# A change to a kernel

A Trainium2 kernel in raw Bass. Each change is traced through the code before it is run; then its result is given, and at the end why.

## The inputs

The reference program's inputs, by name, type and shape:

~~~text
x: float32 [8, 1024, 128]
adj: int32 [8, 1024, 1024]
L0_gnn_W: float32 [128, 128]
L0_gnn_a: float32 [256, 1]
L0_ffn_gamma: float32 [128]
L0_ffn_beta: float32 [128]
L0_ffn_Wr: float32 [128, 8]
L0_ffn_br: float32 [8]
L0_ffn_W1: float32 [8, 128, 256]
L0_ffn_b1: float32 [8, 256]
L0_ffn_W2: float32 [8, 256, 128]
L0_ffn_b2: float32 [8, 128]
L1_gnn_a0: float32 [128]
L1_gnn_a1: float32 [128]
L1_gnn_a2: float32 [128]
L1_gnn_a3: float32 [128]
L1_ffn_Wr: float32 [128, 8]
L1_ffn_br: float32 [8]
L1_ffn_W1: float32 [8, 128, 128]
L1_ffn_b1: float32 [8, 128]
L1_ffn_g1: float32 [8, 128]
L1_ffn_be1: float32 [8, 128]
L1_ffn_m1: float32 [8, 128]
L1_ffn_v1: float32 [8, 128]
L1_ffn_W2: float32 [8, 128, 128]
L1_ffn_b2: float32 [8, 128]
L1_ffn_g2: float32 [8, 128]
L1_ffn_be2: float32 [8, 128]
L1_ffn_m2: float32 [8, 128]
L1_ffn_v2: float32 [8, 128]
L1_ffn_Wo: float32 [8, 128, 128]
L1_ffn_bo: float32 [8, 128]
~~~

## The kernel

This version passes the check below. Parts that the changes do not touch are left out, as marked.

~~~python
from contextlib import ExitStack
from itertools import accumulate
import concourse.bass as bass
from concourse import mybir
F32 = mybir.dt.float32
BF16 = mybir.dt.bfloat16
I32 = mybir.dt.int32
ALU = mybir.AluOpType
ACT = mybir.ActivationFunctionType
AX_X = mybir.AxisListType.X
P = 128
HALF = 512
# ... lines 13 to 35 left out
def program(nc, x, adj, p, out):
    B, N, D = x.shape
    NT = N // P
    E = p["L0_ffn_W1"].shape[0]
# ... lines 40 to 42 left out
    with ExitStack() as whole:
        sems = []
        def sem(name):
            sems.append(name)
            return whole.enter_context(nc.semaphore(name))
        def sb(name, shape, dt=F32, ctx=whole):
            return ctx.enter_context(nc.sbuf_tensor(name, shape, dt))
# ... lines 50 to 59 left out
        WIDE = P + 2 + E
        Wg = sb("Wg", [P, WIDE])
# ... lines 62 to 102 left out
        for n, k in names:
# ... lines 104 to 106 left out
            elif k == 1:
                src = src.rearrange("(o h) -> o h", o=1)
            loads.append((prow[at[n]:at[n] + k, :], src))
        with ExitStack() as ctx:
# ... lines 111 to 148 left out
            def _(dve):
                dve.wait_ge(gat_loaded, 96)
                nc.vector.tensor_scalar(Wg[:, P + 2:WIDE], Wr0[:, :], gb[:, 0:1], None, ALU.mult).then_inc(gat_loaded, 1)
# ... lines 152 to 202 left out
        with ExitStack() as ctx:
# ... lines 204 to 215 left out
            H = tile("H", [P, 2, NT, WIDE])
# ... lines 217 to 226 left out
            m1, m2, k1, dd, ex, s1 = (tile(n, [P, NT]) for n in ("m1", "m2", "k1", "dd", "ex", "s1"))
            CH = tile("CH", [P, NT + 1, E], BF16)
            NEXT = tile("NEXT", [P, E])
            AT = tile("AT", [P, 2, NT])
            before = tile("before", [P, P], BF16)
            mine, upto = tile("mine", [P, E]), tile("upto", [P, E])
            ip, ik = tile("ip", [P, 1], I32), tile("ik", [P, NB], I32)
            rowno, kth, hot = tile("rowno", [P, 1]), tile("kth", [P, NB]), tile("hot", [P, NB])
            pf, ef, used, got, rel = (tile(n, [P, 1]) for n in ("pf", "ef", "used", "got", "rel"))
            ubf, below = tile("ubf", [P, 1], BF16), tile("below", [P, E], BF16)
            taken, rest = tile("taken", [P, 1]), tile("rest", [P, 1])
            within, upto_k = tile("within", [P, 2]), tile("upto_k", [1, 2])
            stored_by, until, UNTIL = tile("stored_by", [1, 2, NB + 1]), tile("until", [1, 2, 2]), tile("UNTIL", [1, 4], I32)
            pick8, full = tile("pick8", [P, E]), tile("full", [P, 1])
            jrow, dest = tile("jrow", [P, 1]), tile("dest", [P, 1])
            tail, koff, kspare = tile("tail", [1, E], I32), tile("koff", [1, NB]), tile("kspare", [1, NB])
            var, half, diff, prod = (tile(n, [P, 2 * E]) for n in ("bn_var", "bn_half", "bn_diff", "bn_prod"))
            lcol, lone = tile("lcol", [P, 1]), tile("lone", [1, 1])
            T = [ctx.enter_context(nc.psum_tensor(f"T{i}", [P, N], F32)) for i in range(2)]
            O = ctx.enter_context(nc.psum_tensor("O", [P, N], F32))
            M = [ctx.enter_context(nc.psum_tensor(f"M{i}", [P, HALF], F32)) for i in range(2)]
            F1T = M[1][:, :].bitcast(BF16)
            mv_ready, inv_ready, dstep, xg_ready, kept, looked, spread_ready, xr_ready = (sem("a_" + n) for n in (
                "mv_ready", "inv_ready", "dve_step", "xg_ready", "kept", "looked", "spread_ready", "xr_ready"))
            xnt_ps, xnt_ready, elt_ps, x_added = ([sem(f"a_{n}{h}") for h in range(2)] for n in (
                "xnt_ps", "xnt_ready", "elt_ps", "x_added"))
            h_ps, h_ready = ([sem(f"a_{n}{k}") for k in range(3)] for n in ("h_ps", "h_ready"))
            root_ready, g_ps, g_ready, f2_ready, f1t_ps, f1r_ready, nm_ready, t_ready, r4_ready, y_ready, pr_ready = (
                sem("a_" + n) for n in ("root_ready", "g_ps", "g_ready", "f2_ready", "f1t_ps", "f1r_ready", "nm_ready", "t_ready", "r4_ready",
                                        "y_ready", "pr_ready"))
            hs_ready, pv_done, ex_ready, el_ready = (sem("a_" + n) for n in ("hs_ready", "pv_done", "ex_ready", "el_ready"))
            (lg_ps, lg_read, dd_ready, share_ready, ch_ready, rk_ps, rk_read, at_ready, cstep, masks, table_step,
             tail_ready, tails, zero_ready, before_ready) = (sem("b_" + n) for n in (
                 "lg_ps", "lg_read", "dd_ready", "share_ready", "ch_ready", "rk_ps", "rk_read", "at_ready", "const_step",
                 "masks", "table_step", "tail_ready", "tails", "zero_ready",
                 "before_ready"))
# ... lines 263 to 268 stand in the diff
            def part(name):
                return NMW[:, ends[name] - sizes[name]:ends[name]]
            XB = part("XB").rearrange("p (k t d) -> p k t d", k=3, t=4)
            XT, W1E, W2E, B1E, RS0 = (part(n).rearrange("p (k n) -> p k n", k=2) for n in ("XT", "W1E", "W2E", "B1E", "RS"))
            ST0, MV0 = (part(n).rearrange("p (t n) -> p t n", t=NT) for n in ("ST", "MV"))
            assert ends["RS"] <= HELD and RING * BLOCK == HELD and HC * BLOCK == N
            YB = NMW[:, HELD:2 * HELD].rearrange("p (k t d) -> p k t d", k=RING, t=4)
            GE = R4[:, :, :].rearrange("p q (c n) -> p q c n", c=HC)
            bN, bU, bY = ([t[:, h * HALF:(h + 1) * HALF] for h in range(2)] for t in (T[0], T[1], O))
            XP = [m[:, :] for m in M]
            turned, xt_ready, w1_ready, w2_ready, u_ready, ge_ready, out_ready, yb_ready = (sem("bb_" + n) for n in (
                "turned", "xt_ready", "w1_ready", "w2_ready", "u_ready", "g_ready", "y_ready", "yb_ready"))
            xb_loaded = [sem(f"bb_xb_loaded{q}") for q in range(3)]
            x0_step, x0_done = sem("bb_x0_step"), sem("bb_x0_done")
            X0_MEANS, X0_ROOT, X0_NORM, X0_TURNED, X0_READ = 1, 3, 5, 7, 9
            JOIN, NORM, TURN, LATE, ROWS_STEP = 27, 33, 35, 17, 2 * E + 1
            OTHERS, ROWS_FROM = RING + 1, RING + 1
            assert HC == 2 and NB == 39 and NT == 8 and ROWS_FROM + E < 18 and EARLY + 16 - 4 <= 24 < JOIN and RING + E // 2 == EARLY == RING + 4
            block = ctx.enter_context(nc.Block())
            THIRD = [(0, 3), (3, 6), (6, 8)]
            MH = [M[0], M[1], M[0]]
            def rows(b, t):
                return X[:, (b * NT + t) * P:(b * NT + t + 1) * P]
            @block.sync
            def _(sp):
                def load(b):
                    for t in range(NT):
                        sp.wait_ge(nm_ready, (b - 1) * NT + t + 1)
                        sp.wait_ge(looked, (b - 1) * NT // 2 + t // 2 + 1)
                        sp.dma_start(ADJ[:, t, :], adj[b, t * P:(t + 1) * P, :]).then_inc(adj_loaded[t], 16)
                def load_x(b, loaded):
                    sp.dma_start(X[:, b * N:(b + 1) * N].rearrange("p (t d) -> p t d", t=NT),
                                 x[b].rearrange("(t p) d -> p t d", p=P)).then_inc(loaded, 16)
                def keep(b):
                    sp.wait_ge(nm_ready, (b + 1) * NT)
                    if b >= 1:
# ... lines 305 to 354 left out
                def late(n):
# ... lines 356 to 362 left out
                    elif w == 3:
                        sp.dma_start(mask0[:, e * HALF:(e + 2) * HALF], kept_masks[0, :, e * HALF:(e + 2) * HALF]
                                     ).then_inc(late_loaded, 16)
                sp.wait_ge(t_ready, LAST * NT)
                sp.wait_ge(table_step, TAKEN)
                for k in range(NB):
# ... lines 369 to 375 left out
                    elif EARLY <= k < EARLY + 4:
                        for j in (2 * k - EARLY - RING, 2 * k - EARLY - RING + 1):
                            store(j)
                    elif k >= EARLY + 4:
# ... lines 380 to 385 left out
            def _(pool):
# ... lines 387 to 396 left out
                def keep_logits(b):
                    for k in range(3):
                        pool.wait_ge(h_ready[k], b + 1)
                    if b >= 3:
                        pool.wait_ge(lg_read, b - 2)
                    g_.tensor_copy(XG[:, b % 3, :, :], H[:, b % 2, :, P + 2:WIDE]).then_inc(xg_ready, 1)
                def root_r(b):
                    pool.wait_ge(spread_ready, b + 1)
                    g_.tensor_tensor(ROOT_R[:, b % 2, :], SPREAD_R[:, b % 2, :], half8, ALU.pow).then_inc(root_ready, 1)
                def norm_r(b):
                    pool.wait_ge(root_ready, b + 1)
                    if b >= 2:
                        pool.wait_ge(sent[b % 2], b // 2 * EACH)
                    for t in range(NT):
                        i = g_.tensor_scalar(XR[b % 2][:, t * P:(t + 1) * P], rows(b, t), LESS_R[:, b % 2, t:t + 1],
                                            ROOT_R[:, b % 2, t:t + 1], ALU.add, ALU.mult)
                    i.then_inc(xr_ready, 1)
                def send(b, kts):
                    for kt in kts:
                        if kt == 0:
                            pool.wait_ge(xr_ready, b + 1)
                            pool.wait_ge(at_ready, b + 1)
                        t = kt % NT
                        g_.indirect_dma_start(sorted_x, bass.IndirectOffsetOnAxis(ap=AT_I[b % 2][:, kt:kt + 1], axis=0),
                                             XR[b % 2][:, t * P:(t + 1) * P], None).then_inc(sent[b % 2], 16)
                g_.memset(EL[:, 0:P], 1.0 / P).then_inc(g_ready, 1)
                root(0)
                g_.memset(zero[:, :], 0.0).then_inc(zero_ready, 1)
                g_.memset(half[:, :], -0.5).then_inc(half_ready, 1)
                g_.affine_select(out=before[:, :], in_=ones[:, :], compare_op=ALU.is_gt, fill=0.0, base=0,
                                pattern=[[1, P]], channel_multiplier=-1).then_inc(before_ready, 1)
                op(g_.iota, ip[:, :], [[0, 1]], base=0, channel_multiplier=1)
                op(g_.iota, ik[:, :], [[1, NB]], base=0, channel_multiplier=0)
                g_.tensor_copy(pf[:, :], ip[:, :]).then_inc(masks, 1)
                g_.tensor_copy(kth[:, :], ik[:, :]).then_inc(masks, 1)
                keep_logits(0)
# ... lines 433 to 440 stand in the diff
                    elif sending >= 0:
                        pool.wait_ge(t_ready, g + 1)
                        k = (c - 1) % NT
                        send(sending, (2 * k, 2 * k + 1))
                    if c == 2 and b + 2 < B:
                        root(b + 2)
                    if c == 4 and b < LAST:
                        keep_logits(b + 1)
                    if c == 5 and b >= 1:
                        root_r(b - 1)
                        norm_r(b - 1)
                    if c == 7 and b == 1:
                        pool.wait_ge(half_ready, 1)
                        pool.wait_ge(var_ready, 2)
                        g_.tensor_tensor(var[:, :], var[:, :], half[:, :], ALU.pow).then_inc(half_ready, 1)
                def send_pair(b, k):
                    send(b, (2 * k, 2 * k + 1))
                def gather(b, t):
                    for k in range(2):
                        col = b * 2 * NT + k * NT + t
                        g_.indirect_dma_start((y0, y1)[b][:, k * NT + t, :], None, sorted_y,
                                             bass.IndirectOffsetOnAxis(ap=ROW_I[:, col:col + 1], axis=0)).then_inc(early, 16)
                send_pair(LAST - 1, 0)
                send_pair(LAST - 1, 1)
                root_r(LAST)
                norm_r(LAST)
                for k in range(2, NT):
                    send_pair(LAST - 1, k)
                for k in range(NT):
                    send_pair(LAST, k)
                pool.wait_ge(table_step, UNTIL_READY)
                for q in range(2):
                    stored = pool.value_load(UNTIL[0:1, q:q + 1], min_val=16 * EARLY // 2, max_val=16 * ((NB + 1 - q) // 2))
                    hold(pool, yb_stored[q], stored)
                pool.wait_ge(x0_step, ROWS_STEP)
                for t in range(NT):
                    pool.wait_ge(turned, 18 + t)
                    gather(0, t)
                pool.wait_ge(x0_done, X0_MEANS)
                g_.tensor_tensor(RS0[:, 0, :], MV0[:, :, 1], eps8, ALU.add).then_inc(x0_done, 1)
                pool.wait_ge(x0_done, X0_MEANS + 1)
                g_.tensor_tensor(RS0[:, 1, :], RS0[:, 0, :], half8, ALU.pow).then_inc(x0_done, 1)
                for q in range(2):
                    stored = pool.value_load(UNTIL[0:1, 2 + q:3 + q], min_val=16 * EARLY // 2, max_val=16 * ((NB + 1 - q) // 2))
                    hold(pool, yb_stored[q], stored)
                pool.wait_ge(early, 16 * 2 * NT)
                for t in range(NT):
                    if 34 + t <= NB:
                        pool.wait_ge(turned, 34 + t)
                    gather(1, t)
            @block.tensor
            def _(pe):
                def turn_x(b, h):
                    if b < 3:
                        pe.wait_ge((x_first, x_second, x_third)[b], 16)
                    elif b == 3:
                        pe.wait_ge(x_rest, 16 * (B - 3))
# ... lines 498 to 504 stand in the diff
                        if b == 3:
                            pe.wait_ge(pcol_step, 2)
                    for t in range(4 * h, 4 * h + 4):
                        i = pe.transpose(M[h][:, t % 4 * P:(t % 4 + 1) * P], rows(b, t), ident[:, :])
                    i.then_inc(xnt_ps[h], 1)
                def project(b, k):
                    pe.wait_ge(xnt_ready[k > 0], b + 1)
                    if k == 0:
                        pe.wait_ge(xnt_ready[1], b + 1)
                    elif k == 2:
                        pe.wait_ge(h_ready[0], b + 1)
                    first, end = THIRD[k]
                    for t in range(first, end):
                        i = pe.matmul(MH[k][:, (t - first) * WIDE:(t - first + 1) * WIDE], XNT[:, t * P:(t + 1) * P], Wg[:, :],
                                      start=True, stop=True)
                    i.then_inc(h_ps[k], 1)
                def turn_f1(b):
                    pe.wait_ge(f2_ready, b + 1)
                    if b >= 2:
                        pe.wait_ge(x_added[1], b - 1)
                    for t in range(NT):
                        i = pe.transpose(F1T[0:3, t * P:(t + 1) * P], F3[:, t, :], identb[:, :])
                    i.then_inc(f1t_ps, 1)
                def turn_el(b, h):
                    pe.wait_ge(el_ready, 2 * b + h + 1)
                    if h == 0 and b + 2 < B:
                        pe.wait_ge(h_ready[2], b + 3)
                    elif h == 0:
# ... lines 533 to 538 stand in the diff
                        i = pe.transpose(M[h][:, t % 4 * P:(t % 4 + 1) * P], EL[:, t * P:(t + 1) * P], ident[:, :])
                    i.then_inc(elt_ps[h], 1)
                def route(b, tiles):
                    pe.wait_ge(x_added[0], b + 1)
                    for t in tiles:
                        i = pe.matmul(M[0][:, t * E:(t + 1) * E], EL[:, t * P:(t + 1) * P], Wg[:, P + 2:WIDE], start=True, stop=True)
# ... lines 545 to 552 stand in the diff
                        i = pe.matmul(RK[:, (t + 1) * E:(NT + 1) * E].rearrange("p (l e) -> p l e", e=E), ones[:, :],
                                      CH[:, t:t + 1, :].to_broadcast([P, later, E]), start=False, stop=(t == NT - 1))
                    i.then_inc(rk_ps, 1)
                def logits(g):
                    b, c = g // NT, g % NT
                    if c == 0:
                        pe.wait_ge(f1r_ready, b + 1)
                    if g >= 2:
                        pe.wait_ge(y_ready, g - 1)
                    t = T[g % 2]
                    for h in range(2):
                        for r in range(4 * h, 4 * h + 4):
                            if c == 0:
                                pe.wait_ge(nm_ready, b * NT + r + 1)
                            pe.matmul(t[:, r * P:(r + 1) * P], NM[:, b % 2, r, c * P:(c + 1) * P],
                                      identb[:, :], start=(r % 4 == 0), stop=False)
                        i = pe.matmul(t[:, h * HALF:(h + 1) * HALF], ones[:, :], F1R[:, b % 2, h * HALF:(h + 1) * HALF],
                                      start=False, stop=True)
                    i.then_inc(t_ready, 1)
                def attend(g, halves=(0, 1)):
                    b, c = g // NT, g % NT
                    pe.wait_ge(hs_ready, g + 1)
                    for h in halves:
                        if c == 0:
                            if b >= 1:
                                pe.wait_ge(el_ready, 2 * b - 1 + h)
                            pe.matmul(O[:, h * HALF:(h + 1) * HALF], ones[:, :], one_row[:, :], start=True, stop=False)
                        pe.matmul(O[:, h * HALF:(h + 1) * HALF], HS[:, g % 3, :], Y[:, g % 4, h * HALF:(h + 1) * HALF],
                                  start=False, stop=(c == NT - 1)).then_inc(pv_done, 1)
                pe.wait_ge(g_ready, 2)
                pe.matmul(T[0][:, 0:WIDE], EL[:, 0:P], Wg[:, :], start=True, stop=True)
                pe.matmul(T[0][:, WIDE:WIDE + E], EL[:, P:2 * P], Wr0[:, :], start=True, stop=True).then_inc(g_ps, 1)
                for h in range(2):
                    turn_x(0, h)
                pe.wait_ge(g_ready, 3)
                for k in range(3):
                    project(0, k)
                turn_f1(0)
                for g in range(G):
                    b, c = g // NT, g % NT
                    logits(g)
                    if c == 1 and b < LAST:
                        for h in range(2):
                            turn_x(b + 1, h)
                    if c == 2 and b < LAST:
                        for k in range(2):
# ... lines 599 to 604 stand in the diff
                    if c == 5 and b >= 1:
                        route(b - 1, range(0, 4))
                    if c == 6 and b < LAST:
                        turn_f1(b + 1)
                    if c == 7 and b == 1:
                        pe.wait_ge(f1r_ready, 3)
                        pe.wait_ge(par_loaded, 16 * len(loads))
# ... lines 612 to 619 stand in the diff
                        pe.matmul(M[1][:, 0:1], before[:, :], ubf[:, :], start=True, stop=True).then_inc(table_step, 1)
                    if b == LAST and c == 2:
                        pe.wait_ge(table_step, 3)
                        pe.matmul(M[0][0:1, 0:EARLY], rel[:, :], hot[:, 0:EARLY], start=True, stop=True)
                        pe.matmul(M[0][0:1, EARLY:2 * EARLY], ef[:, :], hot[:, 0:EARLY], start=True, stop=True
                                  ).then_inc(table_step, 1)
                    if c == 5 and b >= 1:
                        route(b - 1, range(4, NT))
                TB, TC, PL = M[0][:, 0:1 + E], M[1][:, 0:5 * NB + 2], M[1][:, HALF // 2:HALF // 2 + P]
                def turn(k):
                    pe.wait_ge(xb_loaded[k % 3], 16 * (k // 3 + 1))
                    if k < 2:
                        pe.wait_ge(y_ready, G - 1)
                    for t in range(4):
                        j = pe.transpose(bN[k % 2][:, t * P:(t + 1) * P], XB[:, k % 3, t, :], ident[:, :])
                    j.then_inc(turned, 1)
                def result(k):
                    q = k % 2
                    pe.wait_ge(ge_ready, 2 * k + 2)
                    pe.wait_ge(w2_ready, k + 1)
                    if k >= 2:
                        pe.wait_ge(yb_ready, k - 1)
                    else:
                        pe.wait_ge(el_ready, 2 * B)
                    for c in range(HC):
                        for t in range(4):
                            j = pe.matmul(bY[q][:, t * P:(t + 1) * P], GE[:, q, c, t * P:(t + 1) * P], W2E[:, q, c * P:(c + 1) * P],
                                          start=(c == 0 and t == 0), stop=(c == HC - 1 and t == 3))
                    j.then_inc(out_ready, 1)
                def work(k):
                    q = k % 2
                    pe.wait_ge(xt_ready, k + 1)
                    pe.wait_ge(w1_ready, k + 1)
                    if k == 0:
                        pe.wait_ge(y_ready, G)
# ... lines 655 to 685 left out
                rank(LAST - 1)
                for k in range(NB):
# ... lines 688 to 698 left out
                    if k == 3:
                        rank(LAST)
# ... lines 701 to 708 left out
            def _(act):
                def copy_xnt(b, h):
# ... lines 711 to 713 left out
                    nc.scalar.copy(XNT[:, h * HALF:(h + 1) * HALF], M[h][:, :]).then_inc(xnt_ready[h], 1)
                def copy_h(b, k):
# ... lines 716 to 720 left out
                    nc.scalar.copy(H[:, b % 2, first:end, :].rearrange("p t d -> p (t d)"), MH[k][:, 0:(end - first) * WIDE]
                                   ).then_inc(h_ready[k], 1)
                def relu(g):
                    b, c = g // NT, g % NT
                    act.wait_ge(t_ready, g + 1)
# ... lines 726 to 844 left out
            def _(dve):
# ... lines 846 to 852 left out
                def convert(b, t):
                    dve.wait_ge(adj_loaded[t], 16 * (b + 1))
                    if t == 0 and b >= 2:
                        dve.wait_ge(t_ready, (b - 1) * NT)
# ... lines 857 to 881 left out
                def parts(b):
                    for k in range(3):
                        dve.wait_ge(h_ready[k], b + 1)
# ... lines 885 to 897 left out
                def copy_f1(b):
                    dve.wait_ge(f1t_ps, b + 1)
                    if b >= 2:
                        dve.wait_ge(t_ready, (b - 1) * NT)
# ... lines 902 to 916 left out
                def elu(b):
                    for h in range(2):
                        dve.wait_ge(ex_ready, 2 * b + h + 1)
                        el = EL[:, h * HALF:(h + 1) * HALF]
                        v.scalar_tensor_tensor(out=el, in0=el, scalar=1.0, in1=O[:, h * HALF:(h + 1) * HALF], op0=ALU.min,
                                               op1=ALU.max).then_inc(el_ready, 1)
                def add(b):
                    for h in range(2):
                        dve.wait_ge(elt_ps[h], b + 1)
                        xb = X[:, b * N + h * HALF:b * N + (h + 1) * HALF]
                        v.scalar_tensor_tensor(out=xb, in0=M[h][:, :], scalar=-1.0, in1=xb, op0=ALU.add,
                                               op1=ALU.add).then_inc(x_added[h], 1)
                def first_max(logits, top, onehot, number):
                    op(v.tensor_reduce, top[:, :], logits, AX_X, ALU.max)
                    op(v.tensor_tensor, Q[:, :, :], logits, wide(top[:, :]), ALU.is_equal)
                    op(v.tensor_tensor, Q[:, :, :], Q[:, :, :], order[:, :].unsqueeze(1).to_broadcast([P, NT, E]), ALU.mult)
                    op(v.tensor_reduce, k1[:, :], Q[:, :, :], AX_X, ALU.max)
                    v.tensor_copy(number, k1[:, :])
                    op(v.tensor_tensor, onehot, Q[:, :, :], wide(k1[:, :]), ALU.is_equal)
                def choose_first(b):
                    dve.wait_ge(lg_ps, b + 1)
                    dve.wait_ge(xg_ready, b + 1)
                    v.tensor_tensor(LG[:, :, :], M[0][:, 0:NT * E].rearrange("p (t e) -> p t e", e=E), XG[:, b % 3, :, :], ALU.add
                                    ).then_inc(lg_read, 1)
                    dve.wait_ge(lg_read, b + 1)
                    dve.wait_ge(root_ready, b + 1)
                    op(v.tensor_tensor, LG[:, :, :], LG[:, :, :], wide(ROOT_R[:, b % 2, :]), ALU.mult)
                    op(v.tensor_tensor, LG[:, :, :], LG[:, :, :], br0[:, :].unsqueeze(1).to_broadcast([P, NT, E]), ALU.add)
                    first_max(LG[:, :, :], m1, OH1[:, :, :], CHOSEN[:, b * 2 * NT:b * 2 * NT + NT])
                def choose_second(b):
                    op(v.scalar_tensor_tensor, out=L2[:, :, :], in0=OH1[:, :, :], scalar=-1e30, in1=LG[:, :, :],
                       op0=ALU.mult, op1=ALU.add)
                    first_max(L2[:, :, :], m2, OH2[:, :, :], CHOSEN[:, b * 2 * NT + NT:(b + 1) * 2 * NT])
                    v.tensor_tensor(CH[:, 0:NT, :], OH1[:, :, :], OH2[:, :, :], ALU.add).then_inc(ch_ready, 1)
                    v.tensor_tensor(dd[:, :], m2[:, :], m1[:, :], ALU.subtract).then_inc(dd_ready, 1)
# ... lines 952 to 958 stand in the diff
                    dve.wait_ge(rk_read, b + 1)
                    for k, oh in enumerate((OH1, OH2)):
                        op(v.tensor_tensor, Q[:, :, :], SEAT[:, :, :], oh[:, :, :], ALU.mult)
                        op(v.tensor_reduce, AT[:, k, :], Q[:, :, :], AX_X, ALU.add)
                    v.tensor_copy(ROW[:, b * 2 * NT:(b + 1) * 2 * NT], AT[:, :, :].rearrange("p k t -> p (k t)"))
                    if b >= 2:
                        dve.wait_ge(sent[q], b // 2 * EACH)
                    v.tensor_copy(AT_I[q][:, :], AT[:, :, :].rearrange("p k t -> p (k t)")).then_inc(at_ready, 1)
                def shares(b):
                    dve.wait_ge(dd_ready, 2 * b + 2)
                    op(v.tensor_scalar, s1[:, :], ex[:, :], 1.0, None, ALU.add)
                    op(v.reciprocal, s1[:, :], s1[:, :])
                    v.tensor_copy(SHARE[:, b * 2 * NT:b * 2 * NT + NT], s1[:, :])
                    v.tensor_tensor(SHARE[:, b * 2 * NT + NT:(b + 1) * 2 * NT], ex[:, :], s1[:, :], ALU.mult
                                    ).then_inc(share_ready, 1)
                def block_rows():
                    dve.wait_ge(masks, 2)
                    op(v.tensor_reduce, mine[:, :], ident[:, :].rearrange("p (j e) -> p e j", e=E), AX_X, ALU.add)
                    op(v.tensor_tensor, pick8[:, :], mine[:, :], order[:, :], ALU.mult)
                    op(v.tensor_reduce, got[:, :], pick8[:, :], AX_X, ALU.add)
                    op(v.tensor_scalar, upto[:, :], order[:, :], got[:, :], None, ALU.is_lt)
                    op(v.tensor_scalar, ef[:, :], got[:, :], -1.0, float(E), ALU.mult, ALU.add)
                    op(v.tensor_tensor, jrow[:, :], pf[:, :], ef[:, :], ALU.subtract)
                    op(v.tensor_scalar, jrow[:, :], jrow[:, :], float(BLOCK // E), None, ALU.mult)
                    op(v.scalar_tensor_tensor, out=rowno[:, :], in0=ef[:, :], scalar=float(SEATS), in1=jrow[:, :],
                       op0=ALU.mult, op1=ALU.add)
                    for b in range(2):
                        v.tensor_scalar(within[:, b:b + 1], jrow[:, :], (b + 1.0) * N, None, ALU.is_lt)
                    op(v.tensor_scalar, rel[:, :], rowno[:, :], -float(SPARE), None, ALU.add)
                    op(v.tensor_scalar, koff[:, :], kth[0:1, :], float(BLOCK), None, ALU.mult)
                def full_blocks():
                    op(v.tensor_tensor, pick8[:, :], mine[:, :], NEXT[:, :], ALU.mult)
                    op(v.tensor_reduce, got[:, :], pick8[:, :], AX_X, ALU.add)
                    op(v.tensor_scalar, got[:, :], got[:, :], -float(BLOCK), None, ALU.add)
                    op(v.tensor_tensor, full[:, :], got[:, :], rowno[:, :], ALU.is_ge)
                    v.tensor_copy(ubf[:, :], full[:, :]).then_inc(table_step, 1)
                def take_full():
                    dve.wait_ge(table_step, 2)
                    op(v.tensor_copy, got[:, :], M[1][:, 0:1])
                    v.tensor_scalar(hot[:, 0:EARLY], kth[:, 0:EARLY], got[:, :], full[:, :], ALU.is_equal, ALU.mult
                                    ).then_inc(table_step, 1)
                def list_full():
                    dve.wait_ge(table_step, TAKEN - 1)
                    v.tensor_reduce(taken[:, :], hot[:, 0:EARLY], AX_X, ALU.add)
                    v.tensor_scalar(FROM[:, 0:EARLY], M[0][0:1, 0:EARLY], float(SPARE), None, ALU.add)
                    v.tensor_copy(EXPERT[:, 0:EARLY], M[0][0:1, EARLY:2 * EARLY]).then_inc(table_step, 1)
                TB, TC, PL = M[0][:, 0:1 + E], M[1][:, 0:5 * NB + 2], M[1][:, HALF // 2:HALF // 2 + P]
# ... lines 1006 to 1046 left out
                def variances():
                    dve.wait_ge(pcol_step, 1)
                    v.tensor_copy(pcol[:, :], M[1][:, 0:R]).then_inc(pcol_step, 1)
                    dve.wait_ge(pcol_step, 2)
                    for k in range(2):
                        v.tensor_scalar(var[:, k * E:(k + 1) * E], col(f"v{k + 1}"), BN_EPS, None, ALU.add).then_inc(var_ready, 1)
                def batch_norms():
                    dve.wait_ge(half_ready, 2)
                    for k in range(2):
                        u, w = diff[:, k * E:(k + 1) * E], prod[:, k * E:(k + 1) * E]
                        s, t = bn[:, 2 * k * E:(2 * k + 1) * E], bn[:, (2 * k + 1) * E:(2 * k + 2) * E]
                        op(v.tensor_tensor, u, col(f"b{k + 1}"), col(f"m{k + 1}"), ALU.subtract)
                        op(v.tensor_tensor, s, col(f"g{k + 1}"), var[:, k * E:(k + 1) * E], ALU.mult)
                        op(v.tensor_tensor, w, u, s, ALU.mult)
                        v.tensor_tensor(t, w, col(f"be{k + 1}"), ALU.add)
                dve.wait_ge(g_ready, 1)
                v.tensor_scalar(EL[:, P:2 * P], EL[:, 0:P], gb[:, 1:2], float(P), ALU.mult, ALU.mult).then_inc(g_ready, 1)
                dve.wait_ge(g_ps, 1)
                v.tensor_tensor(Wg[:, :], Wg[:, :], T[0][:, 0:WIDE], ALU.subtract)
                v.tensor_tensor(br0[:, :], br0[:, :], T[0][:, WIDE:WIDE + E], ALU.add).then_inc(g_ready, 1)
                dve.wait_ge(x_first, 16)
                stats(0)
                op(v.memset, F1R[:, :, :], 0.0)
                v.memset(one_row[:, :], 1.0 / P)
                for e in range(E):
                    v.memset(NEXT[:, e:e + 1], float(e * SEATS))
                v.memset(CH[:, :, :], 0.0)
                v.memset(stored_by[:, :, :], 0.0)
                for t in range(NT - 3):
                    convert(0, t)
                parts(0)
                convert(0, NT - 3)
                copy_f1(0)
                for t in range(NT - 2, NT):
                    convert(0, t)
                for g in range(G):
                    b, c = g // NT, g % NT
                    if c == 3 and b >= 1:
                        elu(b - 1)
# ... lines 1086 to 1092 stand in the diff
                    if c == 0 and b == 0:
                        dve.wait_ge(x_second, 16)
                        stats(1)
                    if c == STATS and b + 2 < B:
                        if b == 0:
                            dve.wait_ge(x_third, 16)
                        elif b == 1:
                            dve.wait_ge(x_rest, 16 * (B - 3))
                        stats(b + 2)
                    if b == LAST and c == 1:
                        take_full()
                    if b == LAST and c == 2:
                        list_full()
                    if c == 3 and b == 0:
                        block_rows()
                    if c == 2 and b >= 2:
                        shares(b - 2)
                    if c == 4 and b >= 1:
                        add(b - 1)
                    if c == 4 and b < LAST:
                        parts(b + 1)
                    if c == 5 and b >= 1:
                        stats_r(b - 1)
                    if c == 6 and b < LAST:
                        copy_f1(b + 1)
                    if b < LAST:
                        for t in (((), (), (), (0, 1), (2, 3), (4, 5), (6,), (7,)) if b == 0 else ((0,), (), (1, 2, 3), (4, 5), (), (6,), (7,), ()))[c]:
                            convert(b + 1, t)
                    if c == 6 and b >= 1:
                        choose_first(b - 1)
                    if c == 7 and 1 <= b < LAST:
                        choose_second(b - 1)
                    if c == 7 and b == 1:
                        variances()
                    if c == 7 and b == 2:
# ... lines 1128 to 1247 left out
        def edge_attention(kinds, ctx, pre):
# ... lines 1249 to 1266 left out
            M = ctx.enter_context(nc.psum_tensor(pre + "M", [P, HALF], F32))
            (mv_ready, rs_ready, xn_ready, dstep, pstep, xt_ps, xt_ready, made, t_ready, t_read, acc_ready, r4_ready, y_ready,
             shift_ready, pr_ready, pv_done, x_added, xb_ready, next_mv_ready, next_rs_ready, next_xn_ready, nt_ps, nt_ready,
             ft_ready, row_ready, joined) = (either(n) for n in (
                 "mv_ready", "rs_ready", "xn_ready", "dve_step", "pool_step", "xt_ps", "xt_ready", "made", "t_ready",
# ... lines 1272 to 1334 left out
            def _(pe):
                def turn_x(b, h, second=False):
# ... lines 1337 to 1339 left out
                    elif reached(b, 2):
                        hold(pe, nt_ready, 2 * b - 2)
                    for t in range(4):
                        i = pe.transpose(M[:, t * P:(t + 1) * P], XN[:, bass.ts(4 * h + t, P)], ident[:, :])
                    i.then_inc(xt_ps, 1)
                def turn_next(b, h, turned):
# ... lines 1346 to 1350 left out
                    for t in range(4):
                        i = pe.transpose(M[:, t * P:(t + 1) * P], XNN[:, bass.ts(4 * h + t, P)], ident[:, :])
                    i.then_inc(nt_ps, 1)
                def scores(b, r):
                    g = b * NT + r
                    hold(pe, made, g + 1)
                    for k in range(K):
# ... lines 1358 to 1365 left out
                        i.then_inc(t_ready, 1)
# ... lines 1367 to 1384 left out
                def batch(b, first, last):
                    for r in range(NT):
# ... lines 1387 to 1391 left out
                        elif not first:
# ... lines 1393 to 1395 left out
                        elif not first:
# ... lines 1397 to 1411 left out
            def _(act):
                def copy_xt(b, h):
                    act.wait_ge(xt_ps, 2 * b + h + 1)
                    wait(act, t_ready, (b - 1) * NT * K)
                    wait(act, made, (b - 1) * NT)
                    nc.scalar.copy(XT[:, bass.ds((b % 2) * N + h * HALF, HALF)], M[:, :]).then_inc(xt_ready, 1)
                def copy_next(b, h):
                    act.wait_ge(nt_ps, 2 * b + h + 1)
                    nc.scalar.copy(XTN[:, bass.ds(b * N + h * HALF, HALF)], M[:, :]).then_inc(nt_ready, 1)
                def relu(b, r):
                    g = b * NT + r
                    wait(act, y_ready, g - 1)
                    if K > 1:
                        act.wait_ge(t_ready, g * K + 1)
# ... lines 1426 to 1428 left out
                    else:
                        act.wait_ge(t_ready, g + 1)
# ... lines 1431 to 1443 left out
                def batch(b, first, last):
                    for r in range(NT):
# ... lines 1446 to 1450 left out
                        elif not first:
# ... lines 1452 to 1465 left out
            def _(dve):
                step = Count()
                def make(b, r):
# ... lines 1469 to 1471 left out
                    wait(dve, t_ready, (g - 1) * K)
# ... lines 1473 to 1479 left out
                def shift(b, r):
                    g = b * NT + r
                    for k in range(1, K):
                        hold(dve, t_read, g * K + k)
                        dve.wait_ge(t_ready, g * K + k + 1)
# ... lines 1485 to 1530 left out
                def batch(b, first, last):
                    for r in range(NT):
# ... lines 1533 to 1537 left out
                        elif not first:
# ... lines 1539 to 1541 left out
                        elif not first:
# ... lines 1543 to 1568 left out
        def one_kind(ctx):
# ... lines 1570 to 1583 left out
            M = ctx.enter_context(nc.psum_tensor("f_M", [P, HALF], F32))
# ... lines 1585 to 1592 left out
            (mv_ready, rs_ready, xn_ready, dstep, pstep, m_ps, m_read, xta_ready, t_ready, r4_ready, y_ready, pr_ready,
             pv_done, x_added, next_mv_ready, next_rs_ready, next_xn_ready, ft_ready, joined) = (either(n) for n in (
                 "mv_ready", "rs_ready", "xn_ready", "dve_step", "pool_step", "xt_ps", "xt_ready", "made", "t_ready",
# ... lines 1596 to 1603 left out
            def turn_at(b, r):
# ... lines 1605 to 1614 left out
                elif r in (0, 6, 7):
# ... lines 1616 to 1632 left out
            def _(pool):
# ... lines 1634 to 1657 left out
                for b in range(B):
                    for r in range(NT):
                        if b + 2 < B:
# ... lines 1661 to 1663 left out
                            pool.wait_ge(t_ready, b * NT + r + 1)
# ... lines 1665 to 1674 left out
            def _(pe):
                def turn(use):
# ... lines 1677 to 1680 left out
                    for t in range(4 * h, 4 * h + 4):
                        src = XNN[:, t * P:(t + 1) * P] if kind == "n" else xn(b)[:, t * P:(t + 1) * P]
                        i = pe.transpose(M[:, t % 4 * P:(t % 4 + 1) * P], src, ident[:, :])
                    i.then_inc(m_ps, 1)
                def scores(g):
# ... lines 1686 to 1696 left out
                    pe.matmul(T[g % 2][:, HALF:N], xta(b)[:, r * P:(r + 1) * P], xt(b)[:, HALF:N], start=True, stop=True
                              ).then_inc(t_ready, 1)
# ... lines 1699 to 1733 left out
            def _(act):
                def copy_turned(use):
# ... lines 1736 to 1739 left out
                    else:
                        dst = XT[:, b % 2, h * HALF:(h + 1) * HALF]
                        if b >= 3:
                            act.wait_ge(t_ready, (b - 1) * NT)
                            act.wait_ge(xta_ready, 2 * b - 4)
                    nc.scalar.copy(dst, M[:, :]).then_inc(m_read, 1)
                def relu(g):
                    act.wait_ge(t_ready, g + 1)
# ... lines 1748 to 1777 left out
            def _(dve):
# ... lines 1779 to 1816 left out
                def join(b, tiles):
                    for k in range(2):
                        for t in tiles:
                            if k == 0 and b == 1:
                                dve.wait_ge(early, 32 * 2 * NT)
                            elif k == 0:
# ... lines 1823 to 1848 left out
                def weigh(b):
                    for h in range(2):
                        dve.wait_ge(m_read, nth["x", b, h] + 1)
                        if b >= 3:
                            dve.wait_ge(t_ready, (b - 1) * NT)
# ... lines 1854 to 1856 left out
                def prepare(b, r):
# ... lines 1858 to 1865 left out
                    elif b < LAST:
# ... lines 1867 to 1895 left out
        with ExitStack() as ctx:
# ... lines 1897 to 1908 left out
            U1, U2, Y, M = ([ctx.enter_context(nc.psum_tensor(f"e{n}{i}", [P, HALF], F32)) for i in range(2)]
                            for n in ("U1", "U2", "Y", "M"))
# ... lines 1911 to 1944 left out
            def _(pe):
# ... lines 1946 to 1967 left out
                def turn_x(h):
                    pe.wait_ge(xn_ready, h + 1)
                    for t in range(4 * h, 4 * h + 4):
                        i = pe.transpose(M[h][:, t % 4 * P:(t % 4 + 1) * P], XNN[:, t * P:(t + 1) * P], ident[:, :])
# ... lines 1972 to 1982 left out
                def turn_w():
# ... lines 1984 to 1987 left out
                    for h in range(2):
                        for t in range(4):
                            i = pe.transpose(M[h][0:E, t * P:(t + 1) * P], W8[:, 4 * h + t, :], ident[:, :])
# ... lines 1991 to 1999 left out
                def bias():
                    for h in range(2):
                        pe.wait_ge(m_read, 3 + h)
                        for t in range(4):
                            i = pe.matmul(M[h][:, t * P:(t + 1) * P], WT8[:, (4 * h + t) * P:(4 * h + t + 1) * P], bo1[:, :],
# ... lines 2005 to 2053 left out
            def _(dve):
# ... lines 2055 to 2061 left out
                def last_norm():
# ... lines 2063 to 2075 left out
                    for h in range(2):
                        dve.wait_ge(m_ps, h + 1)
                        v.tensor_copy(XTN[:, LAST * N + h * HALF:LAST * N + (h + 1) * HALF], M[h][:, :]).then_inc(m_read, 1)
# ... lines 2079 to 2096 left out
                def copy_shares():
                    dve.wait_ge(w3t_ps, 1)
                    v.tensor_copy(WT3[0:3 * E, :], W3T[0:3 * E, 0:N]).then_inc(wt3_ready, 1)
                    for h in range(2):
                        dve.wait_ge(m_ps, 3 + h)
                        v.tensor_copy(WT8[:, h * HALF:(h + 1) * HALF], M[h][0:E, :]).then_inc(m_read, 1)
                    for k in range(6):
                        copy_spread(k)
                    for h in range(2):
                        dve.wait_ge(m_ps, 5 + h)
                        v.tensor_copy(BIAS[:, h * HALF:(h + 1) * HALF], M[h][:, :]).then_inc(m_read, 1)
# ... lines 2108 to 2155 left out
~~~

## The check

Each version is built for the chip and then run in the instruction-level simulator with its race detector on. The run must end, and the outputs must be finite and agree with the reference within bounds. A version can fail by a data race, a semaphore race, a deadlock, NaN or inf, wrong values, a read of memory that it has not written, or a refusal by the build. The simulator fills memory that was never written with NaN and refuses most reads of bytes that still belong to an earlier tile.

## Change 1, to the kernel above

~~~diff
--- before.py
+++ after.py
@@ -263,6 +263,11 @@
             largest_step, pcol_step, var_ready, half_ready = (sem(n) for n in (
                 "largest_step", "pcol_step", "var_ready", "half_ready"))
             LAST, G, STATS = B - 1, B * NT, 1
+            RK_AT = 3 * WIDE
+            def late_rank(b):
+                return 2 <= b < LAST - 1
+            def ranks_of(b):
+                return M[1][:, RK_AT:RK_AT + (NT + 1) * E] if late_rank(b + 2) else M[0][:, 0:(NT + 1) * E]
             sizes = {"XB": 3 * BLOCK, "XT": 2 * BLOCK, "W1E": 2 * HID, "W2E": 2 * HC * P, "B1E": 2 * HC, "ST": NT * 6,
                      "MV": NT * 2, "RS": NT * 2}
             ends = dict(zip(sizes, accumulate(sizes.values())))
@@ -433,8 +438,25 @@
                 root(1)
                 for g in range(G):
                     b, c = g // NT, g % NT
+                    if b == LAST - 2 and c >= 4:
+                        pairs = [(b - 2, k) for k in ((0, 1), (2,), (3, 4), (5, 6))[c - 4]]
+                    elif late_rank(b) and c >= 4:
+                        pairs = [(b - 2, c - 4)]
+                    elif 3 <= b < LAST - 1:
+                        pairs = [(b - 3, c + 4)]
+                    elif b == LAST - 1 and c == 0:
+                        pairs = [(b - 3, NT - 1)]
+                    elif b == LAST - 1:
+                        pairs = [(b - 2, c - 1)]
+                    else:
+                        pairs = []
                     sending = b - 2 - (c == 0)
-                    if sending == LAST - 2:
+                    if b < LAST:
+                        if pairs:
+                            pool.wait_ge(t_ready, g + 1)
+                        for n, k in pairs:
+                            send(n, (2 * k, 2 * k + 1))
+                    elif sending == LAST - 2:
                         pool.wait_ge(t_ready, g + 1)
                         if c <= NT // 2:
                             send(sending, range(4 * c - 4, 4 * c))
@@ -498,7 +520,7 @@
                     if h == 0:
                         if b >= 1:
                             pe.wait_ge(h_ready[2], b)
-                        if b >= 3:
+                        if b >= 3 and not late_rank(b - 1):
                             pe.wait_ge(rk_read, b - 2)
                     elif b >= 1:
                         pe.wait_ge(f1r_ready, b)
@@ -533,6 +555,8 @@
                         pe.wait_ge(rk_read, b)
                     elif b + 2 < B:
                         pe.wait_ge(h_ready[1], b + 3)
+                        if late_rank(b + 1):
+                            pe.wait_ge(rk_read, b)
                     elif b == LAST:
                         pe.wait_ge(x_added[1], b)
                     for t in range(4 * h, 4 * h + 4):
@@ -545,8 +569,9 @@
                     if tiles[-1] == NT - 1:
                         i.then_inc(lg_ps, 1)
                 def rank(b):
+                    pe.wait_ge(before_ready, 1)
                     pe.wait_ge(ch_ready, b + 1)
-                    RK = M[0]
+                    RK = ranks_of(b)
                     pe.matmul(RK[:, 0:(NT + 1) * E], before[:, :], CH[:, :, :], start=True, stop=False)
                     for t in range(NT):
                         later = NT - t
@@ -599,6 +624,8 @@
                             project(b + 1, k)
                     if c == 3 and b < LAST:
                         project(b + 1, 2)
+                    if c == 3 and late_rank(b):
+                        rank(b - 2)
                     if c == 4 and b >= 1:
                         for h in range(2):
                             turn_el(b - 1, h)
@@ -612,8 +639,7 @@
                         pe.transpose(M[1][:, 0:R], prow[:, :], ident[0:R, 0:R]).then_inc(pcol_step, 1)
                     if g >= 3:
                         attend(g - 3)
-                    if c == 0 and b >= 2:
-                        pe.wait_ge(before_ready, 1)
+                    if c == 0 and b >= LAST - 1:
                         rank(b - 2)
                     if b == LAST and c == 1:
                         pe.wait_ge(table_step, 1)
@@ -952,7 +978,7 @@
                 def seat(b):
                     q = b % 2
                     dve.wait_ge(rk_ps, b + 1)
-                    RK = M[0]
+                    RK = ranks_of(b)
                     op(v.tensor_tensor, SEAT[:, :, :], RK[:, 0:NT * E].rearrange("p (t e) -> p t e", e=E),
                        NEXT[:, :].unsqueeze(1).to_broadcast([P, NT, E]), ALU.add)
                     v.tensor_tensor(NEXT[:, :], NEXT[:, :], RK[:, NT * E:(NT + 1) * E], ALU.add).then_inc(rk_read, 1)
@@ -1086,7 +1112,7 @@
                     shift(g)
                     if g >= 1:
                         share(g - 1)
-                    if c == 0 and b >= 2:
+                    if c == (3 if late_rank(b) else 0) and b >= 2:
                         seat(b - 2)
                         if b == LAST:
                             full_blocks()
~~~

### Trace

1. Hunks in diff order.
   - New names: `RK_AT = 3 * WIDE`, `late_rank`, and `ranks_of`, which picks M[1] or M[0].
   - Pool: a new table of send pairs, touching XR, AT_I, `sent`, `at_ready` and `t_ready`.
   - `turn_x`, half 0: the `rk_read` wait is dropped for some batches (M[0]).
   - `turn_el`, half 1: an `rk_read` wait is added (M[1]).
   - `rank`: `before_ready` moves inside, and RK becomes `ranks_of(b)`.
   - PE loop: `rank(b - 2)` moves to c = 3 for late batches, and stays at c = 0 for b >= LAST-1.
   - `seat`: reads `ranks_of(b)`; DVE calls it at c = 3 or c = 0.

2. Numbers. `HC * BLOCK == N` with HC 2 and N 1024 gives BLOCK 512. NB 39 fits 4B + 7, so B = 8, LAST = 7, G = 64. This value of B is inferred. E = 8 and WIDE = 138, so RK_AT = 414 and RK ends at 414 + 72 = 486 <= 512. `late_rank` holds for 2..5. Ranks 0..3 use M[1] and ranks 4..7 use M[0]. PE and DVE use the same function. The calls for ranks 0..3 fall at (b, 3), b = 2..5. Ranks 4 and 5 come at (6, 0) and (7, 0), with 6 and 7 after the loop. None is lost.

3. Are all send pairs issued once?
   - Batch 0: k 0..3 at (2, 4..7), k 4..7 at (3, 0..3). Batches 1 and 2 follow the same shape; batch 2 ends at (5, 3).
   - Batch 3: 0,1 / 2 / 3,4 / 5,6 at (5, 4..7), then 7 at (6, 0).
   - Batch 4: 0..6 at (6, 1..7). At (7, 0) `sending` = 4 and k = 7.
   - Batch 5: (7, 1..4), four kts of sixteen each time.
   
   The set is complete.

4. Can the `sent` waits deadlock or be met wrongly? `norm_r(n)` on Pool runs at (n+1, 5) and needs all of batch n-2. For n = 2 that batch ends at (3, 3); for n = 5 it ends at (6, 0) against (6, 5). `seat(2)` at (4, 3) needs batch 0; `seat(4)` at (6, 0) needs batch 2, issued by (5, 3); `seat(5)` at (7, 0) needs batch 3, whose last pair is at (6, 0). Batch n cannot add to `sent[n % 2]` before its `xr_ready` and `at_ready`, so each count is a full total of older sends. Both reuses close there.

5. Does Pool at (2, 4) wait for something that needs Pool later? `at_ready` 1 comes from `seat(0)` at DVE (2, 3), which needs `rank(0)` at PE (2, 3). PE there needs `y_ready`, `h_ready[0]` and `ch_ready`, and `choose_first(0)` needed `xg_ready` from an earlier Pool iteration. `keep_logits(3)` is behind the send, but its reader is much later. DVE's `elu(1)` needs attends that PE issues by (2, 2). No cycle appears in printed lines; the body of the ACT loop is left out.

6. M[0] after the dropped wait. At iteration b = 2..5, `turn_x(b+1, 0)` overwrites logits from `route(b-2)`, which `choose_first(b-2)` reads at DVE (b-1, 6). Formerly the rank before it enforced this. Now `logits` at (b, 1) does `pe.wait_ge(y_ready, g - 1)`, that is 8b, covering g = 8b-1. If `shift` makes that increment, DVE had to pass `dve.wait_ge(lg_read, b + 1)` of `choose_first` first. The increment's line is left out; `shift(g)` is the likely owner. For `turn_x(7, 0)`, `late_rank(6)` is false, so `rk_read` >= 5 is waited and rank 4 is covered.

7. M[1] before `rank(b-2)` at c = 3. `turn_x(b+1, 1)` filled the entire bank, columns 414:486 included. `project(b+1, 0)` waits `xnt_ready[1]`, so that data is copied. `project(b+1, 1)` then writes columns 0:414, three closed groups. The first rank matmul has `start=True`, which clears bits but not data, so H values survive. Values are safe.

8. Is ACT's read of those H values finished when rank writes the same bank? The reader is `nc.scalar.copy(H[...], MH[k][:, 0:(end - first) * WIDE])` with k = 1, ending in `h_ready[1]`. Take b = 2.
   - PE after `project(3, 1)`: `attend(15)`; `logits(19)` with `y_ready` >= 18; `project(3, 2)` with `h_ready[0]` >= 4; then rank(0) with `before_ready` >= 1 and `ch_ready` >= 1.
   - `y_ready` 18 speaks of g = 17, c = 1, before this projection was issued.
   - `h_ready[0]` is the copy of M[0], not M[1].
   - `ch_ready` 1 comes from DVE (1, 7).
   
   The only wait for `h_ready[1]` is in `turn_el`, at c = 4, after rank. No printed line places the ACT copy before the rank write.

9. Does disjoint placement save it? Columns 0:414 and 414:486 share no byte, and the offset avoids overwriting. Yet M[1] is one 2 KiB bank and both accesses cover all four quadrants. The Trainium skill's PSUM page says a TensorE write beside a ScalarE read of the same bank and quadrant collides even at disjoint columns. Time gives little margin: `project(b+1, 2)` starts once copy 0 is done and is just two matmuls, while copy 1 may be following copy 0. An ACT order with copy 1 before copy 0 would close it, and that order is in omitted lines.

10. M[1] after rank. `turn_el(b-1, 1)` waits `rk_read` >= b-1, which is exactly seat(b-2)'s increment; its guard `late_rank(b + 1)` with argument b-1 covers 2..5. At h = 1, b+2 < B holds for arguments 1..4, so the branch is reached. The transposes cannot overtake seat's read.

11. CH is read by rank at c = 3 and overwritten by `choose_second(b-1)` at (b, 7); seat's `rk_ps` wait is earlier in DVE order. OH1, OH2 and SEAT are likewise used before `choose_first` at c = 6. NEXT still advances in batch order. `before_ready` and CH's first memset precede rank 0. Operands of the matmuls keep their form, and the 72-column output fits its bank.

12. Weighing. Send accounting, sequence order and values hold. The M[0] reuse closes through `y_ready`. What stays open is step 8: the rank write into M[1] against the ACT copy of `MH[1]`, unordered by printed waits at every late batch. If the race detector works by bank, it should report this first; if it compares bytes alone, the version should pass. The forecast leans slightly to a bank conflict.

Verdict before the run: it fails with a data race (chance of passing: 47 in 100).

### Result

The version failed with a data race.

~~~text
PsumBankConflict: PSUM bank conflict (core 0): Activation READ(M1) and the earlier PE WRITE(M1) both use PSUM bank 7, partitions 0-31, and nothing orders them: the earlier instruction is PE instruction #344 and engine Activation is only synchronized with PE instructions through #329.
Prior Instruction I-3239 :  PE Matmult wait:S[b_ch_ready]>=1 out=[dt.float32@M1_set+414:[[512, 128], [1, 72]]] in=[dt.bfloat16@CH_set:[[72, 128], [1, 72]], dt.bfloat16@before_set:[[128, 128], [1, 128]]] start_tensor_calc=True stop_tensor_calc=False tile_size=(128, 128) tile_position=(0, 0) 
Current Instruction I-5426 : ACT TensorCopy wait:S[a_xg_ready]>=2 out=[dt.float32@H_set+1518:[[2208, 128], [1, 414]]] in=[dt.float32@M1_set:[[512, 128], [1, 414]]]  update:S[a_h_ready1]++1
~~~

## Trying a fix

Step 8 found this fault. The message's PE write at `M1_set+414` is `rank(0)` after `b_ch_ready` >= 1. The Activation read of 414 columns, updating `a_h_ready1`, is the copy for batch 3. A repair can make late ranks wait for that copy, `h_ready[1]` >= b + 2.

~~~diff
--- before.py
+++ after.py
@@ -626,4 +626,5 @@
                         project(b + 1, 2)
                     if c == 3 and late_rank(b):
+                        pe.wait_ge(h_ready[1], b + 2)
                         rank(b - 2)
                     if c == 4 and b >= 1:
~~~

The copy for batch b + 1 brings `h_ready[1]` to b + 2, so it precedes the bank write for b = 2..5. The next increment needs a later projection, so the count stays clean. The new risk is a deadlock: PE now waits before `attend(g - 3)`, and the left-out ACT loop must reach the copy without that attend. The logits of this iteration are already issued, so a pass is likely. A later fault in the send schedule could still appear. Chance of passing: 82 in 100.

The patched version passed the check.

The run confirms that the added wait clears the reported conflict and that the feared deadlock does not occur; the patched version was not run on a chip. The patch cures the fault and keeps all of the change. It gives up the overlap of a late rank, and of the `attend(g - 3)` behind it, with the ACT copy. The rank and its wait could likely also stand after that attend; this was not run.

## Why change 1 failed

The rule is in the Trainium skill's PSUM page: a TensorE write and a ScalarE read collide by bank × quadrant, disjoint columns included.

Before the change, `RK = M[0]` was written at c = 0. By then `turn_el` at the previous c = 4 had waited `h_ready[2]`, the last ACT copy out of M[0].

That page measured such a pair as an error (status 1004) with wrong data read, so a chip run in which the two overlap would be harmed (not run).

The trace in hindsight. The forecast was right, and for the right cause. Step 8 decided it by following PE's waits from `project(3, 1)` to `rank(0)`; step 9 supplied the bank rule.

Two statements are false. Step 8: "The only wait for `h_ready[1]` is in `turn_el`"; `keep_logits` and `parts` wait on every `h_ready[k]` too. It is the only printed one on PE, and the others order nothing for rank. Step 5: `xg_ready` "from an earlier Pool iteration"; `choose_first(0)` needs 1, given by `keep_logits(0)` before the loop.

The result settles that the ACT order left open in steps 8 and 9 does not protect the copy, and that the checker works by bank. The offsets 1518 and 414 confirm WIDE 138; B = 8 stays inferred. Step 6 rested on a guess about `shift`; the patched version passed with that wait still dropped.

To carry over. When a PE write is moved into free columns of a PSUM bank that ScalarE or VectorE still uses, check that a wait, direct or through a chain of waits, puts the write after that use, since disjoint columns in one bank and quadrant still collide.
